# A change to a kernel

A Trainium2 kernel in Tile. Each change is traced through the code before it is run; then its result is given, and at the end why.

## The inputs

The reference program's inputs, by name, type and shape:

~~~text
x: float32 [8, 2048, 128]
adj: int32 [2048, 2048]
L0_gnn_W: float32 [128, 128]
L0_gnn_a: float32 [256, 1]
L0_gnn_node_weights: float32 [2048]
L0_gnn_node_bias: float32 [2048]
L0_gnn_ln_gamma: float32 [128]
L0_gnn_ln_beta: float32 [128]
L1_gnn_W_q: float32 [128, 128]
L1_gnn_W_k: float32 [128, 128]
L1_gnn_W_v: float32 [128, 128]
L1_gnn_W_o: float32 [128, 128]
L1_gnn_b_o: float32 [128]
L2_gnn_W_self: float32 [128, 128]
L2_gnn_b_self: float32 [128]
L2_gnn_W_neigh: float32 [128, 128]
L2_gnn_b_neigh: float32 [128]
L3_gnn_W: float32 [128, 128]
L3_gnn_a: float32 [256, 1]
~~~

## The kernel

This version passes the check below. Parts that the changes do not touch are left out, as marked.

~~~python
import math
from contextlib import ExitStack
import concourse.bass as bass
import concourse.tile as tile
from concourse import mybir
from concourse.masks import make_identity
from concourse._compat import with_exitstack
F32 = mybir.dt.float32
BF16 = mybir.dt.bfloat16
FP8 = mybir.dt.float8e4
I8 = mybir.dt.int8
I32 = mybir.dt.int32
AF = mybir.ActivationFunctionType
ALU = mybir.AluOpType
AX = mybir.AxisListType
P = 128
EPS = 1e-5
ALPHA = 0.2
BIG = float(2.0**127)
HIGHEST = 3.0e38
UP = float(2.0**80)
NH = 4
HD = 32
# ... lines 24 to 47 left out
):
    nc = tc.nc
    B, N, F = x.shape
    T = N // P
    G = T // 4
    assert F == P and N == 2048
    def pool(name, bufs, **kw):
        return ctx.enter_context(tc.tile_pool(name=name, bufs=bufs, **kw))
# ... lines 56 to 62 left out
    mp = pool("mp", 4)
    mg = pool("mg", 2)
    mtp = pool("mtp", 3)
    bp = pool("bp", 2)
    sp2 = pool("sp2", 1)
    hp3 = pool("hp3", 3)
    cp = pool("cp", 6)
    gp = pool("gp", 5)
    abp = pool("abp", 2)
# ... lines 72 to 81 left out
    def new(pool_, tag, s, shape, dt=F32):
        count[0] += 1
        return pool_.tile(list(shape), dt, tag=tag, name=f"{s}_{count[0]}")
    def small(s, shape, dt=F32):
        return new(sl if s.startswith("ln_") else sm, s, s, shape, dt)
    def psum1(s, shape=(P, 4, P), dt=F32):
        return new(ps1, "ps1", s, shape, dt)
    def chunk(s):
        return new(cp, "c", s, (P, 512))
    def flat(t):
        return t.rearrange("p k f -> p (k f)")
    def bc_last(ap, n):
        return ap.unsqueeze(2).to_broadcast([ap.shape[0], ap.shape[1], n])
    def bc_mid(ap, n):
        return ap.unsqueeze(1).to_broadcast([ap.shape[0], n, ap.shape[1]])
    def load_x(b):
        ts = []
        for g in range(G):
            t = new(xp, "x", "x", (P, 4, F))
            nc.sync.dma_start(
                out=t, in_=x[b, g * 512 : (g + 1) * 512, :].rearrange("(t p) f -> p t f", p=P)
            )
            ts.append(t)
        return ts
    xs = {0: load_x(0)}
    ident = const.tile([P, P], F32, name="ident")
    make_identity(nc, ident)
    ident_bf = const.tile([P, P], BF16, name="ident_bf")
    nc.vector.tensor_copy(ident_bf, ident)
    stack = const.tile([P, HD], F32, name="stack")
# ... lines 112 to 114 left out
    neg_half = const.tile([P, T], F32, name="neg_half")
    nc.gpsimd.memset(neg_half, -0.5)
    def load_w(name, ap):
        t = const.tile([P, P], F32, name=name)
        nc.scalar.dma_start(out=t, in_=ap)
        return t
    def load_row(name, ap):
        t = const.tile([P, P], F32, name=name)
        nc.scalar.dma_start(out=t, in_=ap.partition_broadcast(P))
        return t
# ... lines 125 to 138 left out
    NR = 2 * T + 4
    rows = const.tile([NR, P], F32, name="rows")
# ... lines 141 to 144 left out
    cols = const.tile([P, NR], F32, name="cols")
# ... lines 146 to 148 left out
    nw1 = const.tile([P, T], F32, name="nw1")
# ... lines 150 to 153 left out
    w3T = const.tile([P, P], F32, name="w3T")
# ... lines 155 to 157 left out
    wa3 = const.tile([P, 2], F32, name="wa3")
# ... lines 159 to 161 left out
    GROUPS = [(0, 3), (3, 3), (6, 3), (9, 3), (12, 2), (14, 2)]
    pm_all = [dr.tile([P, N], I8, tag=f"pm{it}", name=f"pm_all{it}") for it in range(T)]
    mt_all = [dr.tile([P, T, 512], FP8, tag=f"mt{g}", name=f"mt_all{g}") for g in range(G)]
    mg_all = [
        dr.tile([P, T, n * P], FP8, tag=f"mg{k}", name=f"mg_all{k}")
        for k, (_, n) in enumerate(GROUPS)
    ]
    dv_all = [dr.tile([P, 512], F32, tag=f"dv{g}", name=f"dv_all{g}") for g in range(G)]
    hb_all = [dr.tile([P, 4, P], F32, tag=f"hb{g}", name=f"hb_all{g}") for g in range(G)]
    class Steps(list):
        def add(self, weight, *fns):
            self.append((weight, fns))
        def skewed(self, n, stages, weight):
            for step in range(n + len(stages) - 1):
                fns = [
                    (lambda f=stages[s], i=step - s: f(i))
                    for s in reversed(range(len(stages)))
                    if 0 <= step - s < n
                ]
                self.add(weight * max(len(fns) / len(stages), 0.5), *fns)
        @property
        def weight(self):
            return sum(w for w, _ in self)
    def run(fns):
        for f in fns:
            f()
    def merged(a, b):
        out = Steps()
        wa, wb = a.weight, b.weight
        done = 0.0
        k = 0
        for w, fns in a:
            out.add(w, *fns)
            done += w
            gone = sum(v for v, _ in b[:k])
            while k < len(b) and gone / wb < done / wa:
                out.add(*((b[k][0],) + tuple(b[k][1])))
                gone += b[k][0]
                k += 1
        for w, fns in b[k:]:
            out.add(w, *fns)
        return out
    def norm_stages(src, dst, func):
        st = {}
        def stats(g):
            s = small("ln_s", (P, 4, 6))
            mv = small("ln_mv", (P, 4, 2))
            t = src(g)
            for k in range(4):
                nc.vector.bn_stats(s[:, k, :], t[:, k, :])
            for k in range(4):
                nc.vector.bn_aggr(mv[:, k, :], s[:, k, :])
            ve = small("ln_ve", (P, 4))
            nc.vector.tensor_scalar(ve, mv[:, :, 1], EPS, None, ALU.add)
            st[g] = (mv, ve)
        def root(g):
            mv, ve = st[g]
            r = small("ln_r", (P, 4))
            nc.gpsimd.tensor_tensor(r, ve, neg_half[:, 0:4], ALU.pow)
            st[g] = (mv, r)
        def shift(g):
            mv, r = st[g]
            m = small("ln_m", (P, 4))
            nc.vector.scalar_tensor_tensor(m, mv[:, :, 0], -1.0, r, ALU.mult, ALU.mult)
            st[g] = (m, r)
        def apply(g):
            m, r = st.pop(g)
            t, d = src(g), dst(g)
            for k in range(4):
                nc.scalar.activation(
                    d[:, k, :], t[:, k, :], func, bias=m[:, k : k + 1], scale=r[:, k : k + 1]
                )
        return [stats, root, shift, apply]
    def turn(src, dst):
        pt = psum1("ptr")
        for k in range(4):
            nc.tensor.transpose(pt[:, k, :], src[:, k, 0:P], ident)
        nc.scalar.copy(dst, flat(pt))
    def rows_times(srcT, w, name):
        pt = psum1(name)
        for k in range(4):
            nc.tensor.matmul(pt[:, k, :], srcT[:, k * P : (k + 1) * P], w, start=True, stop=True)
        return pt
    def along_free(col, pt):
        for k in range(col.shape[1]):
            nc.tensor.transpose(pt[:, k, :], col[:, k : k + 1].to_broadcast([P, P]), ident)
    def gat_scores(st, g, hT, a12):
        if g == 0:
            st["s1"] = small("s1", (P, T))
            st["s2"] = small("s2", (P, T))
            st["s2a"] = small("s2a", (P, T))
            st["s2n"] = small("s2n", (P, T))
        c = slice(4 * g, 4 * g + 4)
        pc = psum1("psc", (P, 4, 2))
        for k in range(4):
            nc.tensor.matmul(pc[:, k, :], hT[:, k * P : (k + 1) * P], a12, start=True, stop=True)
        nc.vector.tensor_copy(st["s1"][:, c], pc[:, :, 0])
        nc.vector.tensor_copy(st["s2"][:, c], pc[:, :, 1])
        nc.vector.tensor_scalar(st["s2a"][:, c], st["s2"][:, c], ALPHA, None, ALU.mult)
        nc.vector.tensor_scalar(st["s2n"][:, c], st["s2"][:, c], -1.0 / UP, None, ALU.mult)
    def gat_rows(st, g):
        if g == 0:
            st["s2b"] = new(sp2, "s2b", "s2b", (P, N))
        pt = psum1("ps2b")
        along_free(st["s2n"][:, 4 * g : 4 * g + 4], pt)
        nc.scalar.copy(st["s2b"][:, g * 512 : (g + 1) * 512], flat(pt))
    def gat_loop(st, finish):
        steps = Steps()
        gr = {}
        def fetch(k):
            i0, n = GROUPS[k]
            gr[k] = {
                "pm": [],
                "mt": [],
                "mn": small("mn", (P, 3)),
                "e": {},
            }
        def fetch_mask(k, half):
            i0, n = GROUPS[k]
            t = new(mtp, "mt", "mg", (P, 8, n * P), FP8)
            nc.sync.dma_start(out=t, in_=mg_all[k][:, half * 8 : half * 8 + 8, :])
            gr[k]["mt"].append(t)
        def maximum(k, q):
            i0, n = GROUPS[k]
            if q >= n:
                return
            pm = new(mg, "pm", "pmg", (P, N), I8)
            nc.sync.dma_start(out=pm, in_=pm_all[i0 + q])
            dump = new(op, "dump", "dump", (P, N), BF16)
            nc.vector.tensor_tensor_reduce(
                dump, st["s2b"], pm, UP, HIGHEST, ALU.add, ALU.min, gr[k]["mn"][:, q : q + 1]
            )
        def shifts(k):
            i0, n = GROUPS[k]
            s1 = st["s1"][:, i0 : i0 + n]
            u = small("gu", (P, 3))[:, 0:n]
            nc.vector.tensor_tensor(u, s1, gr[k]["mn"][:, 0:n], ALU.subtract)
            m = small("gm", (P, 3))[:, 0:n]
            nc.vector.scalar_tensor_tensor(m, u, ALPHA, u, ALU.mult, ALU.max)
            ca = small("ca", (P, 3))[:, 0:n]
            nc.vector.tensor_tensor(ca, s1, m, ALU.subtract)
            cb = small("cb", (P, 3))[:, 0:n]
            nc.vector.scalar_tensor_tensor(cb, s1, ALPHA, m, ALU.mult, ALU.subtract)
            gr[k]["ca"], gr[k]["cb"] = ca, cb
# ... lines 306 to 312 left out
        def ahead(k):
            if k >= len(GROUPS):
                return []
            return [
                [lambda: fetch(k), lambda: maximum(k, 0)],
                [lambda: fetch_mask(k, 0), lambda: maximum(k, 1)],
                [lambda: maximum(k, 2)],
                [lambda: shifts(k)],
                [lambda: spread(k, "a")],
                [lambda: spread(k, "b")],
            ]
# ... lines 324 to 341 left out
        def exps(k, jp):
            e = gr[k]["e"][jp]
            nc.scalar.activation(e, e, AF.Exp)
# ... lines 345 to 372 left out
            del gr[k]
        for fns in ahead(0):
            steps.add(2.0, *fns)
        items = [(k, jp) for k in range(len(GROUPS)) for jp in range(T // 2)]
        stages = [low, high, exps, masked, product, ended]
        nxt = []
        for step in range(len(items) + len(stages) - 1):
            fns = []
            if step < len(items):
                k, jp = items[step]
                if jp == 0:
                    nxt = ahead(k + 1)
                if 0 < jp <= len(nxt):
                    fns += nxt[jp - 1]
            for s in reversed(range(len(stages))):
                if 0 <= step - s < len(items):
                    fns.append(lambda f=stages[s], a=items[step - s]: f(*a))
            steps.add(3.0, *fns)
        return steps
    def layer0(b):
        st, h, hT, h2T = {}, {}, {}, {}
        xb = xs[b]
        def hdst(g):
            if g not in h:
                h[g] = new(hp3, "h", "h", (P, 4, P))
            return h[g]
        def weigh(g):
            for k in range(4):
                t = 4 * g + k
                nc.gpsimd.tensor_scalar(
                    h[g][:, k, :], h[g][:, k, :], nw1[:, t : t + 1], nb[:, t : t + 1],
                    ALU.mult, ALU.add,
                )
        def turned(g):
            hT[g] = chunk("h0T")
            turn(h.pop(g), hT[g])
        def project(g):
            if g == 0:
                st["haug"] = new(bp, "big", "haug", (P, T, P + 1))
                nc.gpsimd.memset(st["haug"][:, :, P : P + 1], 1.0)
            pt = rows_times(hT.pop(g), w0, "ph")
            nc.scalar.copy(st["haug"][:, 4 * g : 4 * g + 4, 0:P], pt)
        def hv(g):
            return st["haug"][:, 4 * g : 4 * g + 4, 0:P]
        def scale(g):
            nc.gpsimd.tensor_tensor(hv(g), hv(g), bc_mid(gam, 4), ALU.mult)
        def shift(g):
            nc.gpsimd.tensor_tensor(hv(g), hv(g), bc_mid(bet, 4), ALU.add)
        def turned2(g):
            h2T[g] = chunk("h0nT")
            turn(hv(g), h2T[g])
        pre = Steps()
        pre.skewed(
            G,
            norm_stages(lambda g: xb[g], hdst, AF.Relu)
            + [weigh, turned, project]
            + norm_stages(hv, hv, AF.Identity)
            + [scale, shift, turned2, lambda g: gat_scores(st, g, h2T.pop(g), a12_0)],
            5.0,
        )
        def finish(i0, n, acc, rec):
            hq = new(hpp, "hp", "hp", (P, 3, P))
            ex = new(hpp, "ex", "ex", (P, 3, P))
            for q in range(n):
                nc.vector.scalar_tensor_tensor(
                    hq[:, q, :], acc[:, q, 0:P], rec[:, q : q + 1], st["haug"][:, i0 + q, 0:P],
                    ALU.mult, ALU.add,
                )
            nc.scalar.activation(ex[:, 0:n, :], hq[:, 0:n, :], AF.Exp)
            for q in range(n):
                xg = xb[(i0 + q) // 4][:, (i0 + q) % 4, :]
                nc.vector.scalar_tensor_tensor(xg, ex[:, q, :], 1.0, xg, ALU.min, ALU.add)
                nc.vector.scalar_tensor_tensor(xg, hq[:, q, :], 0.0, xg, ALU.max, ALU.add)
        main = Steps()
        for g in range(G):
            main.add(1.0, lambda g=g: gat_rows(st, g))
        loop = gat_loop(st, finish)
        main.extend(loop)
        return pre, main
    attn = {}
    def before_attention(b):
        xb = xs[b]
        h, hT = {}, {}
        qd = [new(dr2, f"qd{g}", "qd", (P, 512)) for g in range(G)]
        kd = [new(dr2, f"kd{g}", "kd", (P, 512)) for g in range(G)]
        vd = [new(dr2, f"vd{g}", "vd", (NH, P, 4, HD)) for g in range(G)]
        attn[b] = (qd, kd, vd)
        def hdst(g):
            if g not in h:
                h[g] = new(hp3, "h", "h", (P, 4, P))
            return h[g]
        def turned(g):
            hT[g] = chunk("h1T")
            turn(h.pop(g), hT[g])
            nc.gpsimd.tensor_tensor(xb[g], xb[g], bc_mid(bo1, 4), ALU.add)
        def project(g):
            pq = psum1("pq", (P, 512))
            nc.tensor.matmul(pq, wq, hT[g], start=True, stop=True)
            qs = chunk("qs")
            nc.scalar.activation(qs, pq, AF.Copy, scale=-1.0 / (math.sqrt(HD) * UP))
            nc.sync.dma_start(out=qd[g], in_=qs)
            pk = psum1("pk", (P, 512))
            nc.tensor.matmul(pk, wk, hT[g], start=True, stop=True)
            kc = chunk("kc")
            nc.scalar.copy(kc, pk)
            nc.sync.dma_start(out=kd[g], in_=kc)
        def project_v(g):
            pv = rows_times(hT.pop(g), wv, "pv")
            vc = chunk("vc")
            nc.scalar.copy(
                vc.rearrange("p (h k d) -> p h k d", h=NH, k=4),
                pv.rearrange("p k (h d) -> p h k d", h=NH),
            )
            nc.sync.dma_start(
                out=vd[g].rearrange("h p k d -> p h (k d)"),
                in_=vc.rearrange("p (h c) -> p h c", h=NH),
            )
        steps = Steps()
        steps.skewed(
            G,
            norm_stages(lambda g: xb[g], hdst, AF.Relu) + [turned, project, project_v],
            4.0,
        )
        return steps
    def layer2(b):
        xb = xs[b]
        st, h = {}, {}
        hd = [new(dr2, f"hd{g}", "hd", (P, 512)) for g in range(G)]
        def hdst(g):
            if g not in h:
                h[g] = new(hp3, "h", "h", (P, 4, P))
            return h[g]
        def part0(g):
            if g == 0:
                st["hm"] = new(bp, "big", "hm", (P, T, 3, P), BF16)
            t = chunk("h2T")
            turn(h[g], t)
            nc.sync.dma_start(out=hd[g], in_=t)
            nc.scalar.copy(st["hm"][:, 4 * g : 4 * g + 4, 0, :], h[g])
        def rest0(g):
            nc.vector.tensor_tensor(
                h[g], h[g], st["hm"][:, 4 * g : 4 * g + 4, 0, :], ALU.subtract
            )
        def part1(g):
            nc.scalar.copy(st["hm"][:, 4 * g : 4 * g + 4, 1, :], h[g])
        def rest1(g):
# ... lines 519 to 523 left out
        steps = Steps()
        steps.skewed(
            G,
            norm_stages(lambda g: xb[g], hdst, AF.Relu) + [part0, rest0, part1, rest1],
            4.0,
        )
        def fetch(g, half):
            t = new(mtp, "mt", "mt", (P, 8, 512), FP8)
            nc.sync.dma_start(out=t, in_=mt_all[g][:, half * 8 : half * 8 + 8, :])
            st["mt", g, half] = t
        def gather(g, q):
            if q == 0:
                st["pa"] = new(psg, "g", "pagg", (P, 512))
            for j in range(2 * q, 2 * q + 2):
                for s in range(3):
                    nc.tensor.matmul(
                        st["pa"],
                        st["hm"][:, j, s, :],
                        st["mt", g, j // 8][:, j % 8, :],
                        start=(j == 0 and s == 0),
                        stop=(j == T - 1 and s == 2),
                        skip_group_check=True,
                    )
        def mean(g):
            dv = chunk("dv")
            nc.sync.dma_start(out=dv, in_=dv_all[g])
            st["hT"] = chunk("h2T")
            nc.sync.dma_start(out=st["hT"], in_=hd[g])
            st["ag"] = chunk("agT")
            nc.vector.tensor_tensor(st["ag"], st["pa"], dv, ALU.mult)
        def combine(g):
            pt = psum1("pn")
            for k in range(4):
                c = slice(k * P, (k + 1) * P)
                nc.tensor.matmul(pt[:, k, :], st["hT"][:, c], wself, start=True, stop=False)
                nc.tensor.matmul(pt[:, k, :], st["ag"][:, c], wneigh, start=False, stop=True)
            hb = chunk("hb")
            nc.sync.dma_start(out=hb, in_=flat(hb_all[g]))
            y = chunk("y")
            nc.vector.tensor_tensor(y, flat(pt), hb, ALU.add)
            xg = flat(xb[g])
            nc.vector.scalar_tensor_tensor(xg, y, 0.0, xg, ALU.max, ALU.add)
        steps.add(0.5, lambda: fetch(0, 0))
        for g in range(G):
            for q in range(8):
                fns = []
# ... lines 570 to 573 left out
                if q == 2 and g:
                    fns.append(lambda g=g: combine(g - 1))
                fns.append(lambda g=g, q=q: gather(g, q))
                steps.add(1.5, *fns)
            steps.add(1.0, lambda g=g: mean(g))
        steps.add(2.0, lambda: combine(G - 1))
        return steps
    def layer3(b):
        xb = xs[b]
        st, h, hT = {}, {}, {}
        def hdst(g):
            if g not in h:
                h[g] = new(hp3, "h", "h", (P, 4, P))
            return h[g]
        def turned(g):
            hT[g] = chunk("h3T")
            turn(h.pop(g), hT[g])
        def project(g):
            if g == 0:
                st["haug"] = new(bp, "big", "haug", (P, T, P + 1))
                nc.gpsimd.memset(st["haug"][:, :, P : P + 1], 1.0)
            pt = rows_times(hT[g], w3T, "ph3")
            nc.scalar.copy(st["haug"][:, 4 * g : 4 * g + 4, 0:P], pt)
        pre = Steps()
        pre.skewed(
            G,
            norm_stages(lambda g: xb[g], hdst, AF.Relu)
            + [turned, project, lambda g: gat_scores(st, g, hT.pop(g), wa3)],
            3.5,
        )
        for g in range(G):
            pre.add(1.0, lambda g=g: gat_rows(st, g))
        def finish(i0, n, acc, rec):
            for q in range(n):
                it = i0 + q
                xg = xb[it // 4][:, it % 4, :]
                nc.vector.scalar_tensor_tensor(
                    xg, acc[:, q, 0:P], rec[:, q : q + 1], xg, ALU.mult, ALU.add
                )
                if it % 4 == 3:
                    g = it // 4
                    nc.sync.dma_start(
                        out=out[b, g * 512 : (g + 1) * 512, :].rearrange("(t p) f -> p t f", p=P),
                        in_=xb[g],
                    )
        return pre, gat_loop(st, finish)
    pending = []
    ks_t, vv_t, masks = {}, {}, {}
    def heads(b, hh):
        qd, kd, vd = attn[b]
        r = slice(hh * HD, (hh + 1) * HD)
        k = new(kp, "ks", "ks", (P, 512))
        v = new(kp, "vv", "vv", (P, T, HD))
        for g in range(G):
            nc.sync.dma_start(out=k[g * HD : (g + 1) * HD, :], in_=kd[g][r, :])
            nc.sync.dma_start(out=v[:, 4 * g : 4 * g + 4, :], in_=vd[g][hh])
        ks_t[b, hh], vv_t[b, hh] = k, v
    def queries(b, ib, hh):
        t = new(qp, "qr", "qr", (P, 256))
        src = attn[b][0][ib // 2][hh * HD : (hh + 1) * HD, (ib % 2) * 256 : (ib % 2) * 256 + 256]
# ... lines 634 to 639 left out
        masks[b, it] = t
    def scores(blk, t):
        b, hh = blk["b"], blk["hh"]
        sc = new(ps4, "ps4", "sc", (P, N))
        for g in range(4):
            r = slice(g * HD, (g + 1) * HD)
            nc.tensor.matmul(
                sc[:, g * 512 : (g + 1) * 512],
                blk["q"][r, t * P : (t + 1) * P],
                ks_t[b, hh][r, :],
                start=True,
                stop=True,
            )
        e = new(ep, "e", "e", (P, N))
        nc.vector.tensor_tensor_reduce(
            e, sc, masks[b, 2 * blk["ib"] + t], UP, HIGHEST, ALU.add, ALU.min,
            blk["mn"][:, t : t + 1],
        )
        blk["e"].append(e)
# ... lines 659 to 664 left out
    def turned(blk, q):
        pt = psum1("pt", (P, 2, 2, P))
        for c in range(2):
            for t in range(2):
                j = 2 * q + c
                nc.tensor.transpose(pt[:, c, t, :], blk["e"][t][:, j * P : (j + 1) * P], ident)
        eT = new(tp, "eT", "eT", (P, 2, 256))
        src = pt.rearrange("p c t n -> p c (t n)")
        if q % 4 == 3:
            nc.vector.tensor_copy(eT, src)
        else:
            nc.scalar.copy(eT, src)
        blk["eT"][q] = eT
    def values(blk, w):
        pair = blk["pair"]
        if "acc" not in pair:
            pair["acc"] = new(psa, "acc", "acc", (P, 2, 256))
        for g in range(4):
            j = 4 * w + g
            nc.tensor.matmul(
                pair["acc"][g * HD : (g + 1) * HD, blk["hh"] % 2, :],
                vv_t[blk["b"], blk["hh"]][:, j, :],
                blk["eT"][j // 2][:, j % 2, :],
                start=(w == 0),
                stop=(w == T // 4 - 1),
                skip_group_check=True,
            )
    def finished(blk):
        pair, ib, b = blk["pair"], blk["ib"], blk["b"]
        h0 = blk["hh"] - 1
        def copy():
            pair["oT"] = new(op, "oT", "oT", (P, 512))
            nc.scalar.copy(pair["oT"], flat(pair["acc"]))
        def gather():
            po = psum1("po", (P, 2, 2, HD))
            for h in range(2):
                for t in range(2):
                    o = h * 256 + t * P
                    nc.tensor.matmul(
                        po[:, h, t, :], pair["oT"][:, o : o + P], stack, start=True, stop=True
                    )
            rec = small("arec", (P, 4))
            nc.vector.reciprocal(rec, pair["sum"])
            if h0 == 0:
                blk["ao"]["t"] = new(op, "ao", "ao", (P, 2, P))
            ao = blk["ao"]["t"]
            nc.vector.tensor_tensor(
                ao[:, :, h0 * HD : (h0 + 2) * HD].rearrange("p t (h d) -> p h t d", h=2),
                po,
                rec.rearrange("p (h t) -> p h t", h=2).unsqueeze(3).to_broadcast([P, 2, 2, HD]),
                ALU.mult,
            )
        def back():
            pt = psum1("pao", (P, 2, P))
            for t in range(2):
                nc.tensor.transpose(pt[:, t, :], blk["ao"]["t"][:, t, :], ident)
            pair["aoT"] = new(op, "aoT", "aoT", (P, 256))
            nc.scalar.copy(pair["aoT"], flat(pt))
        def add():
            pw = psum1("pwo", (P, 2, P))
            for t in range(2):
                nc.tensor.matmul(
                    pw[:, t, :], pair["aoT"][:, t * P : (t + 1) * P], wo, start=True, stop=True
                )
            k = 2 * (ib % 2)
            xg = xs[b][ib // 2][:, k : k + 2, :]
            nc.vector.tensor_tensor(xg, pw, xg, ALU.add)
        return [copy, gather] + ([back, add] if h0 == 2 else [])
    blocks = [(b, ib, hh) for b in range(B) for ib in range(N // 256) for hh in range(NH)]
    SUB = 12
    state = {"old": None, "older": None, "ahead": None, "pair": None, "ao": None}
    def block_steps(n):
        blk = {"e": [], "eT": {}}
        def begin():
            if n < len(blocks):
                b, ib, hh = blocks[n]
                blk.update(b=b, ib=ib, hh=hh)
                if n == 0:
                    for t in range(2):
                        mask_rows(0, t)
                    heads(0, 0)
                    state["ahead"] = queries(b, ib, hh)
                blk["q"] = state["ahead"]
                blk["mn"] = small("amn", (P, 2))
                if hh % 2 == 0:
                    state["pair"] = {"sum": small("asum", (P, 4))}
                blk["pair"] = state["pair"]
                if hh == 0:
                    state["ao"] = {}
                blk["ao"] = state["ao"]
            else:
                blk["none"] = True
            state["new"] = blk
        def prefetch():
            if n + 1 < len(blocks):
                b, ib, hh = blocks[n + 1]
                if (b, hh) not in ks_t:
                    heads(b, hh)
                state["ahead"] = queries(b, ib, hh)
                if hh in (2, 3) and (ib < N // 256 - 1 or b + 1 < B):
                    b2, i2 = (b, ib + 1) if ib < N // 256 - 1 else (b + 1, 0)
                    mask_rows(b2, 2 * i2 + hh - 2)
        def real(k):
            return state[k] is not None and "none" not in state[k]
        def sub(t, s):
            def go():
                if t == 0 and s == 0:
                    begin()
                old, older = state["old"], state["older"]
                if s == 0 and n < len(blocks):
                    scores(blk, t)
                if t == 0 and s == 1:
                    prefetch()
                if 1 <= s <= 4 and real("old"):
                    q = 4 * t + s - 1
                    turned(old, q)
                    if q % 2 == 1 and q > 1:
                        values(old, (q - 3) // 2)
                if t == 0 and s == 2 and real("older"):
                    values(older, T // 4 - 1)
                    if older["hh"] % 2 == 1:
                        pending.extend(finished(older))
                elif pending:
                    pending.pop(0)()
                if s == 5:
                    if n < len(blocks):
                        exponentials(blk, t)
                    if t == 1:
                        state["older"], state["old"] = old, blk
            return go
        return [sub(t, s) for t in range(2) for s in range(6)]
    nsum = const.tile([P, T], F32, name="nsum")
    def mask_steps():
        steps = Steps()
        st = {}
        def one(it):
# ... lines 801 to 819 left out
                    nc.vector.tensor_copy(dst, pt, saturate=False)
                else:
                    nc.scalar.copy(dst, pt, saturate=False)
            for k, (i0, n) in enumerate(GROUPS):
                if i0 <= it < i0 + n:
                    o = (it - i0) * P
                    nc.sync.dma_start(out=mg_all[k][:, :, o : o + P], in_=st["m"][:, :, c : c + P])
            if it % 4 == 3:
                nc.sync.dma_start(out=mt_all[it // 4], in_=st["m"])
        for it in range(T):
            steps.add(5.0, lambda it=it: one(it))
        def degrees():
            cnt = const.tile([P, T], F32, name="cnt")
            nc.vector.tensor_scalar(cnt, nsum, -1.0 / 64.0, float(N), ALU.mult, ALU.add)
            has = const.tile([P, T], F32, name="has")
            nc.vector.tensor_scalar(has, cnt, 0.0, None, ALU.is_gt)
            deg = const.tile([P, T], F32, name="deg")
            nc.vector.tensor_scalar(deg, cnt, 1.0, None, ALU.max)
            dinv = const.tile([P, T], F32, name="dinv")
# ... lines 839 to 854 left out
    ENGINES = {
# ... lines 856 to 858 left out
        mybir.EngineType.Pool,
    }
    with tc.manual_schedule(engines=ENGINES):
        pre, main = layer0(0)
        for _, fns in merged(mask_steps(), pre):
            run(fns)
        for _, fns in main + before_attention(0):
            run(fns)
        mains = []
        for n in range(len(blocks)):
            mains.extend(block_steps(n))
        per = SUB * NH * (N // 256)
        FIRST, LAST = 2 * SUB + 8, SUB
        for b in range(B):
            side = Steps()
            pre, loop = None, None
            if b + 1 < B:
                xs[b + 1] = load_x(b + 1)
                pre, loop = layer0(b + 1)
            if b >= 1:
                side.extend(layer2(b - 1))
                pre3, loop3 = layer3(b - 1)
                side.extend(pre3)
                side.extend(merged(loop3, pre) if pre is not None else loop3)
            elif pre is not None:
                side.extend(pre)
            if loop is not None:
                side.extend(loop)
                side.extend(before_attention(b + 1))
            total, done, k = side.weight, 0.0, 0
            for s in range(per):
                mains[b * per + s]()
                want = total * (s + 1 - FIRST) / (per - FIRST - LAST)
                while k < len(side) and done < want:
                    run(side[k][1])
                    done += side[k][0]
                    k += 1
            assert k == len(side)
        for f in block_steps(len(blocks)) + block_steps(len(blocks) + 1):
            f()
        assert not pending
        pre3, loop3 = layer3(B - 1)
        for _, fns in layer2(B - 1) + pre3 + loop3:
            run(fns)
_INS = [
    "x",
# ... lines 905 to 923 left out
_OUTS = [((8, 2048, 128), "float32")]
def kernel(**inputs):
# ... lines 926 to 932 left out
    for name in _INS:
        a = _np.ascontiguousarray(inputs[name])
        arrays[f"in_{name}_dram"] = a
        args.append(
            nc.dram_tensor(
# ... lines 938 to 940 left out
    for i, (shape, dtype) in enumerate(_OUTS):
        dt = _mybir.dt.from_np(_np.dtype(dtype))
        args.append(nc.dram_tensor(f"out_{i}_dram", shape, dt, kind="ExternalOutput").ap())
# ... lines 944 to 949 left out
~~~

## The check

Each version is built for the chip and then run in the instruction-level simulator with its race detector on. The run must end, and the outputs must be finite and agree with the reference within bounds. A version can fail by a data race, a semaphore race, a deadlock, NaN or inf, wrong values, a read of memory that it has not written, or a refusal by the build. The simulator fills memory that was never written with NaN and refuses most reads of bytes that still belong to an earlier tile. Tile gives a tile its slot at its first write; tiles of one tag take their slots in the order in which the code first writes them, while other ready work may be reordered; a deadlock over slots is found when the kernel is built.

## Change 1, to the kernel above

~~~diff
--- before.py
+++ after.py
@@ -63,9 +63,10 @@
     mp = pool("mp", 4)
     mg = pool("mg", 2)
     mtp = pool("mtp", 3)
-    bp = pool("bp", 2)
+    bp = pool("bp", 1)
+    h0p = pool("h0p", 1)
     sp2 = pool("sp2", 1)
-    hp3 = pool("hp3", 3)
+    hp3 = pool("hp3", 4)
     cp = pool("cp", 6)
     gp = pool("gp", 5)
     abp = pool("abp", 2)
@@ -94,16 +95,16 @@
         return ap.unsqueeze(2).to_broadcast([ap.shape[0], ap.shape[1], n])
     def bc_mid(ap, n):
         return ap.unsqueeze(1).to_broadcast([ap.shape[0], n, ap.shape[1]])
+    def x_chunk(b, g):
+        return x[b, g * 512 : (g + 1) * 512, :].rearrange("(t p) f -> p t f", p=P)
+    xs = {}
     def load_x(b):
         ts = []
         for g in range(G):
             t = new(xp, "x", "x", (P, 4, F))
-            nc.sync.dma_start(
-                out=t, in_=x[b, g * 512 : (g + 1) * 512, :].rearrange("(t p) f -> p t f", p=P)
-            )
+            nc.sync.dma_start(out=t, in_=x_chunk(b, g))
             ts.append(t)
-        return ts
-    xs = {0: load_x(0)}
+        xs[b].extend(ts)
     ident = const.tile([P, P], F32, name="ident")
     make_identity(nc, ident)
     ident_bf = const.tile([P, P], BF16, name="ident_bf")
@@ -201,7 +202,7 @@
         for w, fns in b[k:]:
             out.add(w, *fns)
         return out
-    def norm_stages(src, dst, func):
+    def norm_stages(src, dst, relu=False):
         st = {}
         def stats(g):
             s = small("ln_s", (P, 4, 6))
@@ -219,24 +220,32 @@
             r = small("ln_r", (P, 4))
             nc.gpsimd.tensor_tensor(r, ve, neg_half[:, 0:4], ALU.pow)
             st[g] = (mv, r)
+        def apply(g):
+            mv, r = st.pop(g)
+            t, d = src(g), dst(g)
+            for k in range(4):
+                nc.vector.tensor_scalar(
+                    d[:, k, :], t[:, k, :], mv[:, k, 0:1], r[:, k : k + 1],
+                    ALU.subtract, ALU.mult,
+                )
         def shift(g):
             mv, r = st[g]
             m = small("ln_m", (P, 4))
             nc.vector.scalar_tensor_tensor(m, mv[:, :, 0], -1.0, r, ALU.mult, ALU.mult)
             st[g] = (m, r)
-        def apply(g):
+        def apply_relu(g):
             m, r = st.pop(g)
             t, d = src(g), dst(g)
             for k in range(4):
                 nc.scalar.activation(
-                    d[:, k, :], t[:, k, :], func, bias=m[:, k : k + 1], scale=r[:, k : k + 1]
+                    d[:, k, :], t[:, k, :], AF.Relu, bias=m[:, k : k + 1], scale=r[:, k : k + 1]
                 )
-        return [stats, root, shift, apply]
-    def turn(src, dst):
+        return [stats, root, shift, apply_relu] if relu else [stats, root, apply]
+    def turn(src, dst, func=AF.Copy):
         pt = psum1("ptr")
         for k in range(4):
             nc.tensor.transpose(pt[:, k, :], src[:, k, 0:P], ident)
-        nc.scalar.copy(dst, flat(pt))
+        nc.scalar.activation(dst, flat(pt), func)
     def rows_times(srcT, w, name):
         pt = psum1(name)
         for k in range(4):
@@ -265,17 +274,21 @@
         pt = psum1("ps2b")
         along_free(st["s2n"][:, 4 * g : 4 * g + 4], pt)
         nc.scalar.copy(st["s2b"][:, g * 512 : (g + 1) * 512], flat(pt))
-    def gat_loop(st, finish):
+    def gat_maximum(st, it):
+        if st.get("mn") is None:
+            st["mn"] = small("mn", (P, T))
+        pm = new(mg, "pm", "pmg", (P, N), I8)
+        nc.sync.dma_start(out=pm, in_=pm_all[it])
+        dump = new(op, "dump", "dump", (P, N), BF16)
+        nc.vector.tensor_tensor_reduce(
+            dump, st["s2b"], pm, UP, HIGHEST, ALU.add, ALU.min, st["mn"][:, it : it + 1]
+        )
+    def gat_loop(st, finish, maxima):
         steps = Steps()
         gr = {}
         def fetch(k):
             i0, n = GROUPS[k]
-            gr[k] = {
-                "pm": [],
-                "mt": [],
-                "mn": small("mn", (P, 3)),
-                "e": {},
-            }
+            gr[k] = {"mt": [], "e": {}}
         def fetch_mask(k, half):
             i0, n = GROUPS[k]
             t = new(mtp, "mt", "mg", (P, 8, n * P), FP8)
@@ -283,19 +296,13 @@
             gr[k]["mt"].append(t)
         def maximum(k, q):
             i0, n = GROUPS[k]
-            if q >= n:
-                return
-            pm = new(mg, "pm", "pmg", (P, N), I8)
-            nc.sync.dma_start(out=pm, in_=pm_all[i0 + q])
-            dump = new(op, "dump", "dump", (P, N), BF16)
-            nc.vector.tensor_tensor_reduce(
-                dump, st["s2b"], pm, UP, HIGHEST, ALU.add, ALU.min, gr[k]["mn"][:, q : q + 1]
-            )
+            if maxima and q < n:
+                gat_maximum(st, i0 + q)
         def shifts(k):
             i0, n = GROUPS[k]
             s1 = st["s1"][:, i0 : i0 + n]
             u = small("gu", (P, 3))[:, 0:n]
-            nc.vector.tensor_tensor(u, s1, gr[k]["mn"][:, 0:n], ALU.subtract)
+            nc.vector.tensor_tensor(u, s1, st["mn"][:, i0 : i0 + n], ALU.subtract)
             m = small("gm", (P, 3))[:, 0:n]
             nc.vector.scalar_tensor_tensor(m, u, ALPHA, u, ALU.mult, ALU.max)
             ca = small("ca", (P, 3))[:, 0:n]
@@ -373,29 +380,29 @@
             del gr[k]
         for fns in ahead(0):
             steps.add(2.0, *fns)
-        items = [(k, jp) for k in range(len(GROUPS)) for jp in range(T // 2)]
+        items = []
+        for k in range(len(GROUPS)):
+            items += [(k, jp) for jp in range(T // 2)] + [None]
         stages = [low, high, exps, masked, product, ended]
         nxt = []
         for step in range(len(items) + len(stages) - 1):
             fns = []
-            if step < len(items):
+            if step < len(items) and items[step]:
                 k, jp = items[step]
                 if jp == 0:
                     nxt = ahead(k + 1)
                 if 0 < jp <= len(nxt):
                     fns += nxt[jp - 1]
             for s in reversed(range(len(stages))):
-                if 0 <= step - s < len(items):
+                if 0 <= step - s < len(items) and items[step - s]:
                     fns.append(lambda f=stages[s], a=items[step - s]: f(*a))
-            steps.add(3.0, *fns)
+            steps.add(2.6, *fns)
         return steps
-    def layer0(b):
+    def layer0_ahead(b):
         st, h, hT, h2T = {}, {}, {}, {}
-        xb = xs[b]
-        def hdst(g):
-            if g not in h:
-                h[g] = new(hp3, "h", "h", (P, 4, P))
-            return h[g]
+        def load(g):
+            h[g] = new(hp3, "h", "h", (P, 4, P))
+            nc.sync.dma_start(out=h[g], in_=x_chunk(b, g))
         def weigh(g):
             for k in range(4):
                 t = 4 * g + k
@@ -408,7 +415,7 @@
             turn(h.pop(g), hT[g])
         def project(g):
             if g == 0:
-                st["haug"] = new(bp, "big", "haug", (P, T, P + 1))
+                st["haug"] = new(h0p, "h0", "haug", (P, T, P + 1))
                 nc.gpsimd.memset(st["haug"][:, :, P : P + 1], 1.0)
             pt = rows_times(hT.pop(g), w0, "ph")
             nc.scalar.copy(st["haug"][:, 4 * g : 4 * g + 4, 0:P], pt)
@@ -421,15 +428,27 @@
         def turned2(g):
             h2T[g] = chunk("h0nT")
             turn(hv(g), h2T[g])
-        pre = Steps()
-        pre.skewed(
+        steps = Steps()
+        steps.skewed(
             G,
-            norm_stages(lambda g: xb[g], hdst, AF.Relu)
+            [load]
+            + norm_stages(lambda g: h[g], lambda g: h[g], relu=True)
             + [weigh, turned, project]
-            + norm_stages(hv, hv, AF.Identity)
+            + norm_stages(hv, hv)
             + [scale, shift, turned2, lambda g: gat_scores(st, g, h2T.pop(g), a12_0)],
-            5.0,
+            1.0,
         )
+        return st, steps
+    def layer0_maxima(st):
+        steps = Steps()
+        st["mn"] = None
+        for g in range(G):
+            steps.add(1.0, lambda g=g: gat_rows(st, g))
+        for it in range(T):
+            steps.add(1.0, lambda it=it: gat_maximum(st, it))
+        return steps
+    def layer0_loop(b, st):
+        xb = xs[b]
         def finish(i0, n, acc, rec):
             hq = new(hpp, "hp", "hp", (P, 3, P))
             ex = new(hpp, "ex", "ex", (P, 3, P))
@@ -443,12 +462,7 @@
                 xg = xb[(i0 + q) // 4][:, (i0 + q) % 4, :]
                 nc.vector.scalar_tensor_tensor(xg, ex[:, q, :], 1.0, xg, ALU.min, ALU.add)
                 nc.vector.scalar_tensor_tensor(xg, hq[:, q, :], 0.0, xg, ALU.max, ALU.add)
-        main = Steps()
-        for g in range(G):
-            main.add(1.0, lambda g=g: gat_rows(st, g))
-        loop = gat_loop(st, finish)
-        main.extend(loop)
-        return pre, main
+        return gat_loop(st, finish, False)
     attn = {}
     def before_attention(b):
         xb = xs[b]
@@ -463,7 +477,7 @@
             return h[g]
         def turned(g):
             hT[g] = chunk("h1T")
-            turn(h.pop(g), hT[g])
+            turn(h.pop(g), hT[g], AF.Relu)
             nc.gpsimd.tensor_tensor(xb[g], xb[g], bc_mid(bo1, 4), ALU.add)
         def project(g):
             pq = psum1("pq", (P, 512))
@@ -490,8 +504,8 @@
         steps = Steps()
         steps.skewed(
             G,
-            norm_stages(lambda g: xb[g], hdst, AF.Relu) + [turned, project, project_v],
-            4.0,
+            norm_stages(lambda g: xb[g], hdst) + [turned, project, project_v],
+            1.0,
         )
         return steps
     def layer2(b):
@@ -506,12 +520,12 @@
             if g == 0:
                 st["hm"] = new(bp, "big", "hm", (P, T, 3, P), BF16)
             t = chunk("h2T")
-            turn(h[g], t)
+            turn(h[g], t, AF.Relu)
             nc.sync.dma_start(out=hd[g], in_=t)
-            nc.scalar.copy(st["hm"][:, 4 * g : 4 * g + 4, 0, :], h[g])
+            nc.scalar.activation(st["hm"][:, 4 * g : 4 * g + 4, 0, :], h[g], AF.Relu)
         def rest0(g):
-            nc.vector.tensor_tensor(
-                h[g], h[g], st["hm"][:, 4 * g : 4 * g + 4, 0, :], ALU.subtract
+            nc.vector.scalar_tensor_tensor(
+                h[g], h[g], 0.0, st["hm"][:, 4 * g : 4 * g + 4, 0, :], ALU.max, ALU.subtract
             )
         def part1(g):
             nc.scalar.copy(st["hm"][:, 4 * g : 4 * g + 4, 1, :], h[g])
@@ -524,7 +538,7 @@
         steps = Steps()
         steps.skewed(
             G,
-            norm_stages(lambda g: xb[g], hdst, AF.Relu) + [part0, rest0, part1, rest1],
+            norm_stages(lambda g: xb[g], hdst) + [part0, rest0, part1, rest1],
             4.0,
         )
         def fetch(g, half):
@@ -563,7 +577,8 @@
             nc.vector.tensor_tensor(y, flat(pt), hb, ALU.add)
             xg = flat(xb[g])
             nc.vector.scalar_tensor_tensor(xg, y, 0.0, xg, ALU.max, ALU.add)
-        steps.add(0.5, lambda: fetch(0, 0))
+        agg = Steps()
+        agg.add(0.3, lambda: fetch(0, 0))
         for g in range(G):
             for q in range(8):
                 fns = []
@@ -574,10 +589,10 @@
                 if q == 2 and g:
                     fns.append(lambda g=g: combine(g - 1))
                 fns.append(lambda g=g, q=q: gather(g, q))
-                steps.add(1.5, *fns)
-            steps.add(1.0, lambda g=g: mean(g))
-        steps.add(2.0, lambda: combine(G - 1))
-        return steps
+                agg.add(0.3, *fns)
+            agg.add(0.3, lambda g=g: mean(g))
+        agg.add(1.0, lambda: combine(G - 1))
+        return steps, agg
     def layer3(b):
         xb = xs[b]
         st, h, hT = {}, {}, {}
@@ -587,7 +602,7 @@
             return h[g]
         def turned(g):
             hT[g] = chunk("h3T")
-            turn(h.pop(g), hT[g])
+            turn(h.pop(g), hT[g], AF.Relu)
         def project(g):
             if g == 0:
                 st["haug"] = new(bp, "big", "haug", (P, T, P + 1))
@@ -597,9 +612,9 @@
         pre = Steps()
         pre.skewed(
             G,
-            norm_stages(lambda g: xb[g], hdst, AF.Relu)
+            norm_stages(lambda g: xb[g], hdst)
             + [turned, project, lambda g: gat_scores(st, g, hT.pop(g), wa3)],
-            3.5,
+            1.0,
         )
         for g in range(G):
             pre.add(1.0, lambda g=g: gat_rows(st, g))
@@ -616,7 +631,7 @@
                         out=out[b, g * 512 : (g + 1) * 512, :].rearrange("(t p) f -> p t f", p=P),
                         in_=xb[g],
                     )
-        return pre, gat_loop(st, finish)
+        return pre, gat_loop(st, finish, True)
     pending = []
     ks_t, vv_t, masks = {}, {}, {}
     def heads(b, hh):
@@ -650,9 +665,12 @@
                 start=True,
                 stop=True,
             )
+        blk["sc"] = sc
+    def masked_scores(blk, t):
+        b = blk["b"]
         e = new(ep, "e", "e", (P, N))
         nc.vector.tensor_tensor_reduce(
-            e, sc, masks[b, 2 * blk["ib"] + t], UP, HIGHEST, ALU.add, ALU.min,
+            e, blk["sc"], masks[b, 2 * blk["ib"] + t], UP, HIGHEST, ALU.add, ALU.min,
             blk["mn"][:, t : t + 1],
         )
         blk["e"].append(e)
@@ -668,12 +686,10 @@
             for t in range(2):
                 j = 2 * q + c
                 nc.tensor.transpose(pt[:, c, t, :], blk["e"][t][:, j * P : (j + 1) * P], ident)
+        blk["pt"] = pt
+    def copied(blk, q):
         eT = new(tp, "eT", "eT", (P, 2, 256))
-        src = pt.rearrange("p c t n -> p c (t n)")
-        if q % 4 == 3:
-            nc.vector.tensor_copy(eT, src)
-        else:
-            nc.scalar.copy(eT, src)
+        nc.scalar.copy(eT, blk["pt"].rearrange("p c t n -> p c (t n)"))
         blk["eT"][q] = eT
     def values(blk, w):
         pair = blk["pair"]
@@ -732,7 +748,7 @@
         return [copy, gather] + ([back, add] if h0 == 2 else [])
     blocks = [(b, ib, hh) for b in range(B) for ib in range(N // 256) for hh in range(NH)]
     SUB = 12
-    state = {"old": None, "older": None, "ahead": None, "pair": None, "ao": None}
+    state = {"copy": None, "old": None, "older": None, "ahead": None, "pair": None, "ao": None}
     def block_steps(n):
         blk = {"e": [], "eT": {}}
         def begin():
@@ -771,19 +787,28 @@
                 if t == 0 and s == 0:
                     begin()
                 old, older = state["old"], state["older"]
-                if s == 0 and n < len(blocks):
-                    scores(blk, t)
+                if s == 0:
+                    if n < len(blocks):
+                        scores(blk, t)
+                if s == 1 and t == 0 and real("older"):
+                    values(older, T // 4 - 1)
+                if s == 1 and t == 1 and real("old"):
+                    values(old, 1)
+                if s == 5 and real("old"):
+                    values(old, 2 * t)
+                if 1 <= s <= 4 and real("old"):
+                    turned(old, 4 * t + s - 1)
+                if state["copy"]:
+                    state["copy"]()
+                    state["copy"] = None
+                if 1 <= s <= 4 and real("old"):
+                    state["copy"] = lambda: copied(old, 4 * t + s - 1)
+                if s == 1 and n < len(blocks):
+                    masked_scores(blk, t)
                 if t == 0 and s == 1:
                     prefetch()
-                if 1 <= s <= 4 and real("old"):
-                    q = 4 * t + s - 1
-                    turned(old, q)
-                    if q % 2 == 1 and q > 1:
-                        values(old, (q - 3) // 2)
-                if t == 0 and s == 2 and real("older"):
-                    values(older, T // 4 - 1)
-                    if older["hh"] % 2 == 1:
-                        pending.extend(finished(older))
+                if t == 0 and s == 1 and real("older") and older["hh"] % 2 == 1:
+                    pending.extend(finished(older))
                 elif pending:
                     pending.pop(0)()
                 if s == 5:
@@ -820,12 +845,15 @@
                     nc.vector.tensor_copy(dst, pt, saturate=False)
                 else:
                     nc.scalar.copy(dst, pt, saturate=False)
-            for k, (i0, n) in enumerate(GROUPS):
-                if i0 <= it < i0 + n:
-                    o = (it - i0) * P
-                    nc.sync.dma_start(out=mg_all[k][:, :, o : o + P], in_=st["m"][:, :, c : c + P])
             if it % 4 == 3:
                 nc.sync.dma_start(out=mt_all[it // 4], in_=st["m"])
+                for k, (i0, n) in enumerate(GROUPS):
+                    lo, hi = max(i0, it - 3), min(i0 + n, it + 1)
+                    if lo < hi:
+                        nc.sync.dma_start(
+                            out=mg_all[k][:, :, (lo - i0) * P : (hi - i0) * P],
+                            in_=st["m"][:, :, (lo - it + 3) * P : (hi - it + 3) * P],
+                        )
         for it in range(T):
             steps.add(5.0, lambda it=it: one(it))
         def degrees():
@@ -859,46 +887,65 @@
         mybir.EngineType.Pool,
     }
     with tc.manual_schedule(engines=ENGINES):
-        pre, main = layer0(0)
+        st0, pre = layer0_ahead(0)
+        xs[0] = []
+        load_x(0)
         for _, fns in merged(mask_steps(), pre):
             run(fns)
-        for _, fns in main + before_attention(0):
+        rest = Steps()
+        rest.extend(layer0_maxima(st0))
+        rest.extend(layer0_loop(0, st0))
+        rest.extend(before_attention(0))
+        for _, fns in rest:
             run(fns)
         mains = []
-        for n in range(len(blocks)):
+        for n in range(len(blocks) + 2):
             mains.extend(block_steps(n))
         per = SUB * NH * (N // 256)
-        FIRST, LAST = 2 * SUB + 8, SUB
+        LAG = 2 * SUB + 8
+        pos = 0
+        sts = {}
         for b in range(B):
             side = Steps()
-            pre, loop = None, None
+            if b >= 1:
+                pre2, agg = layer2(b - 1)
+                side.extend(pre2)
+                pre3, loop3 = layer3(b - 1)
+            else:
+                agg = pre3 = loop3 = None
+                sts[1], pre = layer0_ahead(1)
+                side.extend(pre)
             if b + 1 < B:
-                xs[b + 1] = load_x(b + 1)
-                pre, loop = layer0(b + 1)
-            if b >= 1:
-                side.extend(layer2(b - 1))
-                pre3, loop3 = layer3(b - 1)
-                side.extend(pre3)
-                side.extend(merged(loop3, pre) if pre is not None else loop3)
-            elif pre is not None:
-                side.extend(pre)
-            if loop is not None:
-                side.extend(loop)
-                side.extend(before_attention(b + 1))
+                xs[b + 1] = []
+                top = layer0_maxima(sts[b + 1])
+                side.extend(merged(agg, top) if agg else top)
+                side.add(0.0, lambda b=b: load_x(b + 1))
+                loop0 = layer0_loop(b + 1, sts[b + 1])
+                side.extend(merged(loop0, pre3) if pre3 else loop0)
+                tail = before_attention(b + 1)
+                if b + 2 < B:
+                    sts[b + 2], pre0 = layer0_ahead(b + 2)
+                    tail.extend(pre0)
+                side.extend(merged(loop3, tail) if loop3 else tail)
+            else:
+                side.extend(agg + pre3 + loop3)
+            end = (b + 1) * per + LAG if b + 1 < B else len(mains)
+            first = pos
             total, done, k = side.weight, 0.0, 0
-            for s in range(per):
-                mains[b * per + s]()
-                want = total * (s + 1 - FIRST) / (per - FIRST - LAST)
-                while k < len(side) and done < want:
+            while pos < end:
+                mains[pos]()
+                pos += 1
+                want = total * (pos - first) / (end - first)
+                while k < len(side) and done <= want:
                     run(side[k][1])
                     done += side[k][0]
                     k += 1
-            assert k == len(side)
-        for f in block_steps(len(blocks)) + block_steps(len(blocks) + 1):
-            f()
+            for _, fns in side[k:]:
+                run(fns)
         assert not pending
+        pre2, agg = layer2(B - 1)
         pre3, loop3 = layer3(B - 1)
-        for _, fns in layer2(B - 1) + pre3 + loop3:
+        for _, fns in pre2 + agg + pre3 + loop3:
             run(fns)
 _INS = [
     "x",
~~~

### Trace

1. The hunks in the diff's order.
 - `bp` goes from 2 slots to 1; new pool `h0p` has 1; `hp3` goes from 3 to 4.
 - `load_x` fills the list `xs[b]` in place; `x_chunk` is new.
 - `norm_stages` gains a three-stage Vector form; `turn` takes a function, so Relu moves into the PSUM evacuation.
 - `gat_maximum` writes one `(P, T)` tile `mn`; `gat_loop` takes `maxima` and puts a gap after each group.
 - `layer0` splits into `layer0_ahead` (tags `h`, `h0`), `layer0_maxima` and `layer0_loop`.
 - `before_attention`, `layer2` and `layer3` use the deferred Relu and new weights; `layer2` returns two lists.
 - `scores` splits into `scores` and `masked_scores` through `blk["sc"]`; `turned` splits into `turned` and `copied` through `blk["pt"]`.
 - `mg_all` stores are batched every fourth `it`.
 - The driver interleaves side work with `mains` up to `(b + 1) * per + LAG`.

2. Space. Per partition, `big` is the larger of hm (16·3·128·2 = 12288 bytes) and haug (16·129·4 = 8256 bytes). Two slots took 24576. Now one takes 12288, `h0` takes 8256, and one more `h` takes 2048, for 22592. The sum falls. The wider `mn` costs little.

3. Is the Vector `apply` legal? It has two fp32 `[P, 1]` scalars and one tensor input; the Trainium skill requires two such scalars to share a dtype, and they do. It computes (x − mean)·r. Relu then comes in `turn(..., AF.Relu)` for attention, layer2 and layer3. In `rest0`, `0.0, ..., ALU.max, ALU.subtract` gives relu(h) − hm0, which matches part0's Relu. Layer0 keeps `relu=True` because `weigh` follows. The arithmetic holds.

4. Slots with one `big`. In phase b, hm is written in `pre2` and last read in `agg`; layer3's haug is written in `pre3`, later in the list. It is read through `loop3`, before the next phase's hm. Layer0's `h0` is read in `loop0`, and the next write is in `tail`, after it. In `layer0_ahead`, four `h` tiles are loaded and all four fit. `s2b` in its one slot: layer0's printed readers are the maxima in `top`, which precede `pre3`. The reads in `low`, `high` and `spread` are left out, so nothing is claimed of them.

5. `xs`. `layer0_loop` takes `xb = xs[b]` while the list is empty, and `load_x` extends that same list before `loop0` runs. The names resolve.

6. Mask stores. At `it = 3`, group 0 takes columns 0:384 and group 1 gets out 0:128 from in 384:512. At `it = 7`, group 1 gets out 128:384 from in 0:256 and group 2 gets 0:256 from 256:512. All columns of these groups are covered.

7. `sc`. `scores(blk, t)` runs at s = 0 and `masked_scores` at s = 1, before the next `scores`. One name suffices.

8. `pt`. Can `copied` read the wrong transpose? At t = 0, s = 1, `turned(old, 0)` sets `blk["pt"]` to tile 0 and the copy of q = 0 is queued. At s = 2 the code first runs `turned(old, 4 * t + s - 1)`, setting `blk["pt"]` to tile 1, and only then `state["copy"]()`. That is `copied(old, 0)`, which reads `blk["pt"]`, now tile 1. So eT[0] holds tile 1, eT[1] tile 2 and eT[2] tile 3. At s = 5 no `turned` runs and eT[3] holds tile 3. The second half repeats this with tiles 5, 6, 7, 7. The lambda binds `old`, `t` and `s` correctly, but the tile is looked up late. `values` then pairs v blocks with the wrong probabilities: finite but wrong output.

9. `values` order. Window 0 at t = 0, s = 5 needs eT[0] and eT[1], copied at s = 2 and s = 3. Window 1 at t = 1, s = 1 needs eT[2] and eT[3], copied at s = 4 and s = 5. Window 3 is at the next block's s = 1, and the pair's `copy` pops at s = 2, before the next `acc` at s = 5. These orders hold, and hh = 0 finishes before the `start` of hh = 1 clears the bank's bits.

10. Driver. Is `before_attention(b + 1)` traced before `heads(b + 1, 0)` reads `kd` and `vd`? The reader is `prefetch` in block n = 31 at t = 0, s = 1: `if (b, hh) not in ks_t: heads(b, hh)`. `per` is 12·4·8 = 384, so this is `mains[31*12 + 1]`, index 373. `LAG` is 32, so phase 0 runs from 0 to 416.

11. Weights in phase 0.
 - `layer0_ahead(1)` has 15 stages and 18 steps at 0.5: 9.
 - `layer0_maxima`: 4 + 16 = 20.
 - `load_x`: 0.
 - `loop0`: 6·2.0 + (54 + 5)·2.6 = 165.4; `pre3` is None, so it is unmerged.
 - `before_attention(1)`, 6 stages in 9 steps: 6·0.5 + 3·0.667 = 5.
 - `layer0_ahead(2)`: 9.

 The total is 208.4, and `loop3` is None, so the tail is last.

12. Before `mains[373]` the latest target is 208.4·373/416 = 186.9. With `done <= want` the last step can overshoot by at most 2.6, to 189.5. `before_attention(1)` begins only at 9 + 20 + 165.4 = 194.4. So not one of its steps has been emitted. `attn[1]` exists, because building `tail` fills it with tile objects, so Python raises no KeyError.

13. `heads(1, 0)` therefore emits `nc.sync.dma_start(out=k[...], in_=kd[g][r, :])` and the `vd` read on tiles whose only writes (`out=kd[g]`, `out=vd[g]...`) come later in the code. `queries` for the same block is partly left out, but it names `attn[b][0]`. Tile orders by tracing, so no read-after-write edge to those later stores can exist, and the DRAM tiles have had no first write. The removed `FIRST, LAST` pacing ended the side at per − 12, which closed this hole.

14. Middle phases. In phase 1, `before_attention(2)` is merged into the first part of `loop3`, about 36 % through it, so it is likely emitted ahead of block 63. Phase 0 alone suffices for the failure.

15. Weighing. Two faults are certain on every schedule: batch 1's first heads read K and V tiles before anything has written them, and `copied` takes the following transpose. The wrong values would show only in the final comparison, while the unwritten read stops the run earlier, at the build or in the simulator. The forecast is a read of never-written memory, with wrong values next.

Verdict before the run: it reads memory that it has not written, or goes out of bounds (chance of passing: 2 in 100).

### Result

The version produced NaN or inf.

~~~text
NonfiniteError: kd_411_2153 has 16384 nan elements, 100%
~~~

## Trying a fix

Steps 10 to 13 hold: `kd_411_2153` is read as 32 × 512 = 16384 unwritten elements. Removing `LAST` did it. Phase 6, whose tail is `before_attention(7)` alone, is late too. Side work must finish before block 31 prefetches, while layer2 keeps `LAG`. Step 8 needs per-`q` tiles.

~~~diff
--- before.py
+++ after.py
@@ -687,8 +687,8 @@
                 j = 2 * q + c
                 nc.tensor.transpose(pt[:, c, t, :], blk["e"][t][:, j * P : (j + 1) * P], ident)
-        blk["pt"] = pt
+        blk["pt", q] = pt
     def copied(blk, q):
         eT = new(tp, "eT", "eT", (P, 2, 256))
-        nc.scalar.copy(eT, blk["pt"].rearrange("p c t n -> p c (t n)"))
+        nc.scalar.copy(eT, blk["pt", q].rearrange("p c t n -> p c (t n)"))
         blk["eT"][q] = eT
     def values(blk, w):
@@ -936,5 +936,6 @@
                 mains[pos]()
                 pos += 1
-                want = total * (pos - first) / (end - first)
+                due = end - LAG - SUB if b + 1 < B else end
+                want = total * (pos - first) / (due - first)
                 while k < len(side) and done <= want:
                     run(side[k][1])
~~~

Each phase but the last now empties its side list by `(b + 1) * per - SUB`, 372 in phase 0, before the reader at 373; the next phase still waits for `LAG`. Each copy reads its own transpose. Now two `pt` tiles overlap, so `ps1` likely needs two slots; its count is left out. The faulty version already held tile 3 across side work, which makes one slot unlikely. A hidden slot deadlock or wrong value remains possible, but a pass is expected. Chance of passing: 84 in 100.

The patched version passed the check.

The run confirms that draining the side list by `due` and keying `pt` by `q` together pass; the patched version was not run on a chip. Neither hunk was tested alone, and no run failed on phase 6. Removing `LAST` alone did not make the work late: the change also moved the end of phase 0 to 416, and an end at 384 would have given a target of 202.4 before `mains[373]`, past the last step of `before_attention(1)` at 198.9. "Side work must finish" also asks more than the reader needs: only `before_attention(b + 1)` has to be emitted before the prefetch, and `layer0_ahead(b + 2)` may come later. The patch cures both faults. In every phase but the last, the final 44 steps of `mains` (`LAG + SUB`) carry no side work. The slot count of `ps1` remains a guess at a left-out line.

## Why change 1 failed

Tile orders accesses as they are traced, so a load traced ahead of a store gets no wait for it. The check's statement names the outcome, NaN or inf, and what leads to it: a read of memory that the version has not written, which the simulator fills with NaN. In the passing kernel, the removed `FIRST, LAST` pacing finished the side work by `per - LAST`, ahead of the prefetch. The late lookup was absent there, since `turned` copied its own `pt` at once. A chip would be harmed: with nothing to hold it back, the load would take stale bytes (not run).

The trace in hindsight. Steps 10 to 13 decided it; the recount gives 165.4, 208.4, 186.9, 189.5 and 194.4 again. Step 13's read ahead of the first write did not stop the build: the build gave a program, and the read ran under a `kd` name. Step 15's "at the build or in the simulator" is settled: the simulator, as NaN. Step 14 covers phase 1 correctly (target about 361 against about 286 for the last step of `before_attention(2)`) but leaves out phase 6, where the last step of `before_attention(7)` sits near 382 of 398 against a target near 353.5. Step 8's fault stands in the code, though the message does not show it; the patched version lacks it. Step 6's listed stores leave out columns 256:384 of group 2, which `it = 11` stores; its conclusion holds. Step 4 rests partly on left-out stages, while steps 7 to 9 follow from printed lines.

To carry over. When a change re-paces interleaved work lists, compute for each phase, the first and last included, the step at which the producer of a tile that another list reads is emitted and the step at which its first reader is; the producer must come first. When an evacuation is deferred by a step, check that it still finds its own tile, whether the source is bound at once or looked up later under a key per tile.
